# A change to a kernel

A Trainium2 kernel in Tile for eight cores. Each change is traced through the code before it is run; then its result is given, and at the end why.

## The inputs

From the reference program:

~~~python
kernel_name = 'mk_metaformer_d1_conv_nhwc512_r4_15d77f'
_drawn_inputs = setup_float32
def setup_float32(seed: int=0):
    np.random.seed(seed)
    _w = jnp.asarray
    def _rec_inputs():
        import jax
        import jax.numpy as jnp
        _gk = jax.random.key(0)
        x = -0.000125 + 0.9999 * jax.random.normal(jax.random.fold_in(_gk, 1), (16, 16, 16, 128), jnp.float32)
        return x
    x = _rec_inputs()
    def _L0_conv_setup():
        import jax, jax.numpy as jnp
        import numpy as np
        GROUPS = 8
        STRIDES = (1, 1)
        DILATION = (1, 1)
        key = jax.random.key(0)
        k1, k2, k3 = jax.random.split(key, 3)
        inputs = jax.random.normal(k1, (16, 16, 16, 128), dtype=jnp.float32)
        kernel = jax.random.normal(k2, (3, 3, 128 // GROUPS, 128), dtype=jnp.float32) * 0.05
        bias = jax.random.normal(k3, (128,), dtype=jnp.float32) * 0.05
        return {'inputs': inputs, 'kernel': kernel, 'bias': bias}
    _L0_conv_all = _L0_conv_setup()
    _L0_conv_in = {k: v for k, v in _L0_conv_all.items() if k in ('kernel', 'bias')}
    del _L0_conv_all
    def _L0_ffn_setup():
        import jax, jax.numpy as jnp
        import numpy as np
        B, S, D, H, E, K = (2, 512, 128, 256, 8, 2)
        def _moe(x, router_w, w_gate, w_up, w_down):
            bsz, seq, d = x.shape
            flat = x.reshape(-1, d)
            logits = flat @ router_w.T
            topk_vals, topk_idx = jax.lax.top_k(logits, K)
            topk_w = jax.nn.softmax(topk_vals, axis=-1)
            s = flat.shape[0]
            dense_w = jnp.zeros((s, E), dtype=flat.dtype).at[jnp.arange(s)[:, None], topk_idx].add(topk_w)
            g = jnp.einsum('sd,edh->esh', flat, w_gate)
            u = jnp.einsum('sd,edh->esh', flat, w_up)
            y = jnp.einsum('esh,ehd->esd', jax.nn.silu(g) * u, w_down)
            out = jnp.einsum('esd,se->sd', y, dense_w)
            return out.reshape(bsz, seq, d)
        key = jax.random.key(0)
        k1, k2, k3, k4, k5 = jax.random.split(key, 5)
        return {'x': jax.random.normal(k1, (B, S, D), dtype=jnp.float32), 'router_w': jax.random.normal(k2, (E, D), dtype=jnp.float32) * D ** (-0.5), 'w_gate': jax.random.normal(k3, (E, D, H), dtype=jnp.float32) * D ** (-0.5), 'w_up': jax.random.normal(k4, (E, D, H), dtype=jnp.float32) * D ** (-0.5), 'w_down': jax.random.normal(k5, (E, H, D), dtype=jnp.float32) * H ** (-0.5)}
    _L0_ffn_all = _L0_ffn_setup()
    _L0_ffn_in = {k: v for k, v in _L0_ffn_all.items() if k in ('router_w', 'w_gate', 'w_up', 'w_down')}
    del _L0_ffn_all
    return {'x': x, 'L0_conv_kernel': _L0_conv_in['kernel'], 'L0_conv_bias': _L0_conv_in['bias'], 'L0_ffn_router_w': _L0_ffn_in['router_w'], 'L0_ffn_w_gate': _L0_ffn_in['w_gate'], 'L0_ffn_w_up': _L0_ffn_in['w_up'], 'L0_ffn_w_down': _L0_ffn_in['w_down']}
def setup_float32(seed=0):
    import zlib
    import numpy as np
    out = dict(_drawn_inputs(seed))
    spreads = {}
    factors = {}
    for name, (base, spread) in spreads.items():
        noise = np.random.default_rng([zlib.crc32(name.encode()), seed]).standard_normal(out[name].shape)
        drawn = base * np.exp(spread * noise) if base else spread * noise
        out[name] = jnp.asarray(drawn.astype(out[name].dtype))
    for name, factor in factors.items():
        out[name] = (out[name] * factor).astype(out[name].dtype)
    return out
def setup_inputs():
    return {k: jnp.asarray(v).astype(jnp.bfloat16) for k, v in setup_float32(0).items()}
~~~

## The kernel

This version passes the check below.

~~~python
import concourse.bass as bass
from concourse import mybir
from concourse.libnrt import (
    PhysicalAddress,
    get_dma_mask_from_physical,
    logical_to_physical_core_id,
)
BF = mybir.dt.bfloat16
F32 = mybir.dt.float32
ACT = mybir.ActivationFunctionType
ALU = mybir.AluOpType
ENG = mybir.EngineType
NE = 8
NT = 4
NWARM = 5
def input_shard_spec():
    return {"x": (("core_a", "core_b", "hbm"), None, None, None)}
def kernel(tc, ins, outs):
    nc = tc.nc
    x, ck, cb = ins["x"], ins["L0_conv_kernel"], ins["L0_conv_bias"]
    rw, wg, wu, wd = (
        ins["L0_ffn_router_w"],
        ins["L0_ffn_w_gate"],
        ins["L0_ffn_w_up"],
        ins["L0_ffn_w_down"],
    )
    out = outs[0]
    with (
        tc.sbuf_pool(name="const", bufs=1) as const,
        tc.sbuf_pool(name="ffn", bufs=4) as ffn,
        tc.psum_pool(name="pm", bufs=2) as pm,
        tc.psum_pool(name="pg", bufs=2) as pg,
        tc.psum_pool(name="pu", bufs=2) as pu,
        tc.psum_pool(name="po", bufs=2) as po,
        tc.manual_schedule(engines={ENG.PE, ENG.DVE, ENG.Activation, ENG.Pool}),
    ):
        recv = const.tile([128, 8, NT, 128], BF, name="recv")
        res = const.tile([128, NT, 128], BF, name="res")
        kst = const.tile([128, 9, 128], BF, name="kst")
        warm = const.tile([128, 512], BF, name="warm")
        nc.vector.memset(warm[:], 0.0)
        xs = [const.tile([128, 2, 128], BF, name=f"xs{b}") for b in range(2)]
        xv = x.rearrange("b (t h) w c -> b (h w) t c", t=2)
        nc.sync.dma_start(out=xs[0][:, 0], in_=xv[0][:, 0])
        nc.scalar.dma_start(out=xs[0][:, 1], in_=xv[0][:, 1])
        nc.vector.memset(kst[:], 0.0)
        nc.scalar.dma_start(out=kst[0:16], in_=ck.rearrange("kh kw i o -> i (kh kw) o"))
        nc.sync.dma_start(out=xs[1][:], in_=xv[1])
        bias = const.tile([128, 128], BF, name="bias")
        nc.sync.dma_start(out=bias[:], in_=cb[:].partition_broadcast(128))
        rwT = const.tile([128, NE], BF, name="rwT")
        wgs = const.tile([128, NE, 256], BF, name="wgs")
        wus = const.tile([128, NE, 256], BF, name="wus")
        wds = const.tile([128, NE, 2, 128], BF, name="wds")
        wgv, wuv = wg.rearrange("e d h -> d e h"), wu.rearrange("e d h -> d e h")
        wdv = wd.rearrange("e (p c) d -> p e c d", c=2)
        nc.sync.dma_start(out=wgs[:, 0:2], in_=wgv[:, 0:2])
        with nc.allow_non_contiguous_dma("small transposed router load"):
            nc.sync.dma_start(out=rwT[:], in_=rw.rearrange("e d -> d e"))
        nc.sync.dma_start(out=wgs[:, 2:4], in_=wgv[:, 2:4])
        nc.sync.dma_start(out=wus[:, 0:4], in_=wuv[:, 0:4])
        nc.sync.dma_start(out=wds[:, 0:4], in_=wdv[:, 0:4])
        nc.sync.dma_start(out=wgs[:, 4:8], in_=wgv[:, 4:8])
        nc.sync.dma_start(out=wus[:, 4:8], in_=wuv[:, 4:8])
        nc.sync.dma_start(out=wds[:, 4:8], in_=wdv[:, 4:8])
        ident = const.tile([128, 128], BF, name="ident")
        avg = const.tile([128, 128], BF, name="avg")
        zsel = const.tile([128, 240], BF, name="zsel")
        shl = const.tile([128, 8, 16], BF, name="shl")
        shr = const.tile([128, 8, 16], BF, name="shr")
        xpad = [[const.tile([128, 288], BF, name=f"xpad{b}_{kw}") for kw in range(3)] for b in range(2)]
        eps1 = const.tile([128, 1], F32, name="eps1")
        eps2 = const.tile([128, 1], F32, name="eps2")
        scr = const.tile([128, 1], F32, name="scr")
        mhalf = const.tile([128, NT, 1], F32, name="mhalf")
        nc.vector.memset(eps1[:], 1e-6)
        nc.vector.memset(eps2[:], 1e-5)
        nc.vector.memset(mhalf[:], -0.5)
        nc.vector.memset(avg[:], 1.0 / 128)
        for b in range(2):
            for kw in range(3):
                nc.vector.memset(xpad[b][kw][:, 0:16], 0.0)
                nc.vector.memset(xpad[b][kw][:, 272:288], 0.0)
        nc.gpsimd.memset(zsel[:], 0.0)
        nc.gpsimd.affine_select(out=zsel[:], in_=zsel[:], compare_op=ALU.not_equal, fill=1.0,
                                base=112, pattern=[[-1, 240]], channel_multiplier=1)
        nc.gpsimd.memset(ident[:], 0.0)
        nc.gpsimd.affine_select(out=ident[:], in_=ident[:], compare_op=ALU.not_equal, fill=1.0,
                                base=0, pattern=[[-1, 128]], channel_multiplier=1)
        nc.gpsimd.memset(shl[:], 0.0)
        nc.gpsimd.memset(shr[:], 0.0)
        nc.gpsimd.affine_select(out=shl[:, :, 1:16], in_=shl[:, :, 1:16], compare_op=ALU.not_equal, fill=1.0,
                                base=0, pattern=[[-16, 8], [-1, 15]], channel_multiplier=1)
        nc.gpsimd.affine_select(out=shr[:, :, 0:15], in_=shr[:, :, 0:15], compare_op=ALU.not_equal, fill=1.0,
                                base=-1, pattern=[[-16, 8], [-1, 15]], channel_multiplier=1)
        perm = [shl[:].rearrange("p h w -> p (h w)"), ident[:], shr[:].rearrange("p h w -> p (h w)")]
        wps = pg.tile([128, 512], F32, name="wps", tag="pg")
        def warmup(n, cols=512):
            for _ in range(n):
                nc.tensor.matmul(wps[:, 0:cols], lhsT=warm[:, 0:128], rhs=warm[:, 0:cols], start=True, stop=True)
        kbd = const.tile([128, 9, 128], BF, name="kbd")
        def build_kernel():
            pools = [(po, "po"), (po, "po"), (pu, "pu")]
            for r, (pool, tag) in enumerate(pools):
                kps = pool.tile([128, 3, 128], F32, name=f"kps{r}", tag=tag)
                for g in range(8):
                    nc.tensor.matmul(kps[:, :, 16 * g : 16 * g + 16], lhsT=zsel[:, 112 - 16 * g : 240 - 16 * g],
                                     rhs=kst[:, 3 * r : 3 * r + 3, 16 * g : 16 * g + 16], start=True, stop=True)
                nc.scalar.copy(kbd[:, 3 * r : 3 * r + 3], kps[:])
        def small(name, n=1):
            return const.tile([128, n], F32, name=name)
        xh = [const.tile([128, 2, 128], BF, name=f"xh{b}") for b in range(2)]
        def ln1_stats(b):
            st = const.tile([128, 2, 6], F32, name=f"st1_{b}")
            mv = const.tile([128, 2, 2], F32, name=f"mv1_{b}")
            sd = const.tile([128, 2, 1], F32, name=f"sd1_{b}")
            for t in range(2):
                nc.vector.bn_stats(out=st[:, t], in_=xs[b][:, t])
            for t in range(2):
                nc.vector.bn_aggr(out=mv[:, t], in_=st[:, t])
            nc.scalar.activation(sd[:], mv[:, :, 1:2], ACT.Sqrt, bias=eps1[:])
            return mv, sd
        def ln1_norm(b, mv, sd, eng):
            rs = const.tile([128, 2, 1], F32, name=f"rs1_{b}")
            nc.vector.reciprocal(rs[:], sd[:])
            for t in range(2):
                eng.tensor_scalar(out=xh[b][:, t], in0=xs[b][:, t], scalar1=mv[:, t, 0:1],
                                        scalar2=rs[:, t, 0:1], op0=ALU.subtract, op1=ALU.mult)
        def transposes(b):
            pts = {kw: pool.tile([128, 256], BF, name=f"pt{kw}", tag=tag)
                   for kw, pool, tag in ((1, pm, "pm"), (0, pg, "pg"), (2, pu, "pu"))}
            for t in range(2):
                for kw in (1, 0, 2):
                    nc.tensor.transpose(pts[kw][:, 128 * t : 128 * t + 128], xh[b][:, t], perm[kw])
            return pts
        def xpad_copy(b, pts, kw, copy):
            copy(xpad[b][kw][:, 16:272], pts[kw][:])
        tt = [const.tile([128, 128], F32, name=f"tt{i}") for i in range(NT)]
        th = [const.tile([128, 128], BF, name=f"th{i}") for i in range(NT)]
        thT = [const.tile([128, 128], BF, name=f"thT{i}") for i in range(NT)]
        ths = [const.tile([128, NE, 128], BF, name=f"ths{i}") for i in range(NT)]
        wdg = [const.tile([128, NE, 128], BF, name=f"wdg{i}") for i in range(NT)]
        def conv(i, pool, tag):
            b, t = divmod(i, 2)
            cps = pool.tile([128, 128], F32, name="cps", tag=tag)
            nc.tensor.matmul(cps[:], lhsT=avg[:], rhs=bias[:], start=True, stop=False)
            ks = [(kh, kw) for kw in (1, 0, 2) for kh in range(3)]
            for kh, kw in ks:
                r0 = 8 * t + kh
                nc.tensor.matmul(cps[:], lhsT=xpad[b][kw][:, 16 * r0 : 16 * r0 + 128],
                                 rhs=kbd[:, 3 * kh + kw], start=False, stop=((kh, kw) == ks[-1]))
            return cps
        def residual(i, cps):
            b, t = divmod(i, 2)
            nc.vector.scalar_tensor_tensor(out=tt[i][:], in0=cps[:], scalar=0.0, in1=xs[b][:, t],
                                           op0=ALU.max, op1=ALU.add)
        mv2 = const.tile([128, NT, 2], F32, name="mv2")
        rs2 = const.tile([128, NT, 1], F32, name="rs2")
        def ln2_stats(i):
            st = small(f"st2_{i}", 6)
            nc.vector.bn_stats(out=st[:], in_=tt[i][:])
            return st
        def ln2_aggr(i, st):
            nc.vector.bn_aggr(out=mv2[:, i], in_=st[:])
        def ln2_sqrt(i):
            nc.scalar.activation(rs2[:, i], mv2[:, i, 1:2], ACT.Sqrt, bias=eps2[:])
        def ln2_pow(lo, hi):
            nc.gpsimd.tensor_scalar(out=rs2[:, lo:hi], in0=mv2[:, lo:hi, 1:2], scalar1=1e-5, scalar2=None, op0=ALU.add)
            nc.gpsimd.tensor_tensor(out=rs2[:, lo:hi], in0=rs2[:, lo:hi], in1=mhalf[:, lo:hi], op=ALU.pow)
        def ln2_norm(i, eng):
            eng.tensor_scalar(out=th[i][:], in0=tt[i][:], scalar1=mv2[:, i, 0:1],
                              scalar2=rs2[:, i, 0:1], op0=ALU.subtract, op1=ALU.mult)
        def tok_t(i, copy):
            pt2 = pm.tile([128, 128], BF, name="pt2", tag="pm")
            nc.tensor.transpose(pt2[:], th[i][:], ident[:])
            copy(thT[i][:], pt2[:])
        def logits(i):
            lg = pm.tile([128, NE], F32, name="lg", tag="pm")
            nc.tensor.matmul(lg[:], lhsT=thT[i][:], rhs=rwT[:], start=True, stop=True)
            return lg
        def route(i, lg):
            top, nsm, mk, tz = small(f"top{i}", 8), small(f"nsm{i}"), small(f"mk{i}", NE), small(f"tz{i}", NE)
            nc.vector.max(out=top[:], in_=lg[:])
            nc.vector.tensor_scalar(out=mk[:], in0=lg[:], scalar1=top[:, 1:2], scalar2=0.5,
                                    op0=ALU.is_ge, op1=ALU.mult)
            nc.vector.tensor_scalar(out=nsm[:], in0=top[:, 0:1], scalar1=top[:, 1:2], scalar2=-0.5,
                                    op0=ALU.add, op1=ALU.mult)
            nc.scalar.activation(tz[:], lg[:], ACT.Tanh, bias=nsm[:])
            return tz, mk
        def weights(i, tz, mk):
            w = const.tile([128, NE], BF, name=f"w{i}")
            nc.vector.scalar_tensor_tensor(out=w[:], in0=tz[:], scalar=1.0, in1=mk[:],
                                           op0=ALU.add, op1=ALU.mult)
            return w
        def diag(i, w, step):
            for e in range(0, NE, step):
                nc.gpsimd.affine_select(
                    out=wdg[i][:, e : e + step], in_=w[:, e : e + step].unsqueeze(2).broadcast_to([128, step, 128]),
                    compare_op=ALU.is_equal, fill=0.0, base=0, pattern=[[0, step], [-1, 128]], channel_multiplier=1)
        def scaled(i, e, n, copy):
            sp = pm.tile([128, 4, 128], F32, name="sp", tag="pm")
            for j in range(n):
                nc.tensor.matmul(sp[:, j], lhsT=th[i][:], rhs=wdg[i][:, e + j], start=True, stop=True)
            copy(ths[i][:, e : e + n], sp[:, 0:n])
        ysb = const.tile([128, NE, 128], BF, name="ysb")
        ops, gq, uq, hq, yq = {}, {}, {}, {}, {}
        def gate(s):
            i, p = divmod(s, 4)
            gps = pg.tile([128, 2, 2, 128], F32, name="gps", tag="pg")
            for j in range(2):
                for c in range(2):
                    nc.tensor.matmul(gps[:, j, c], lhsT=wgs[:, 2 * p + j, c::2], rhs=thT[i][:], start=True, stop=True)
            sg = ffn.tile([128, 2, 2, 128], BF, name="sg")
            nc.scalar.activation(sg[:], gps[:], ACT.Silu)
            gq[s] = sg
        def up(s):
            i, p = divmod(s, 4)
            ups = pu.tile([128, 2, 2, 128], F32, name="ups", tag="pu")
            for j in range(2):
                e = 2 * p + j
                rhs = ths[i][:, e] if i else thT[i][:]
                for c in range(2):
                    nc.tensor.matmul(ups[:, j, c], lhsT=wus[:, e, c::2], rhs=rhs, start=True, stop=True)
            uq[s] = ups
        def hid(s):
            h = ffn.tile([128, 2, 2, 128], BF, name="h")
            nc.vector.tensor_tensor(out=h[:], in0=gq.pop(s)[:], in1=uq.pop(s)[:], op=ALU.mult)
            hq[s] = h
        def down(s):
            i, p = divmod(s, 4)
            h = hq.pop(s)
            if i == 0:
                if p % 2 == 0:
                    yq[p // 2] = pm.tile([128, 4, 128], F32, name="yps", tag="pm")
                for j in range(2):
                    for c in range(2):
                        nc.tensor.matmul(yq[p // 2][:, 2 * (p % 2) + j], lhsT=h[:, j, c], rhs=wds[:, 2 * p + j, c],
                                         start=(c == 0), stop=(c == 1))
                if p % 2:
                    nc.scalar.copy(ysb[:, 2 * p - 2 : 2 * p + 2], yq[p // 2][:])
                return
            if p == 0:
                ops[i] = po.tile([128, 128], F32, name="ops", tag="po")
            for j in range(2):
                for c in range(2):
                    nc.tensor.matmul(ops[i][:], lhsT=h[:, j, c], rhs=wds[:, 2 * p + j, c],
                                     start=(p == 0 and j == 0 and c == 0), stop=(p == 3 and j == 1 and c == 1))
            if p == 3:
                nc.vector.tensor_tensor(out=res[:, i], in0=tt[i][:], in1=ops[i][:], op=ALU.add)
        def combine():
            ops[0] = po.tile([128, 128], F32, name="ops", tag="po")
            for e in range(NE):
                nc.tensor.matmul(ops[0][:], lhsT=wdg[0][:, e], rhs=ysb[:, e], start=(e == 0), stop=(e == NE - 1))
            nc.vector.tensor_tensor(out=res[:, 0], in0=tt[0][:], in1=ops[0][:], op=ALU.add)
        vcopy, acopy = nc.vector.tensor_copy, nc.scalar.copy
        ov = out.rearrange("(r b) (t h) w c -> (h w) r (b t) c", b=2, t=2)
        groups = [(0, 2), (2, 3), (3, 4)]
        def exchange(cc, q):
            lo, hi = groups[q]
            for arm in tc.SwitchCoreId([ENG.Pool, ENG.SP], n=128):
                rank = arm.logical % 8
                if rank == 0:
                    if q == 0:
                        cc.wait_entry_barrier(synchronizes=[recv[:]])
                    nc.sync.dma_start(out=ov[:, 0, lo:hi], in_=res[:, lo:hi])
                    inc = sum(
                        get_dma_mask_from_physical(
                            logical_to_physical_core_id(arm.logical + r), arm.pa.phys
                        ).bit_count()
                        for r in range(1, 8)
                    )
                    cc.wait_inc(cc.sems[q], inc, acquire=[recv[:, 1:8, lo:hi]])
                    for i in range(lo, hi):
                        nc.sync.dma_start(out=ov[:, 1:8, i], in_=recv[:, 1:8, i])
                else:
                    dst = PhysicalAddress.from_phys(
                        logical_to_physical_core_id(arm.logical - rank), node_id=arm.node_id_4
                    )
                    cc.remote_dma(
                        recv[:, rank, lo:hi], res[:, lo:hi], remote_sem=cc.sems[q],
                        pid=dst.pnc, routing_id=dst.rid,
                        dma_engine_mask=get_dma_mask_from_physical(arm.pa.phys, dst.phys),
                    )
        with tc.collective(replica_groups=[list(range(8))], shared_outs=[recv[:]], sems=3) as cc:
            warmup(NWARM)
            dve, pool = nc.vector, nc.gpsimd
            n0 = ln1_stats(0)
            build_kernel()
            ln1_norm(0, *n0, dve)
            warmup(2, 256)
            pt = transposes(0)
            n1 = ln1_stats(1)
            warmup(3, 128)
            xpad_copy(0, pt, 1, vcopy)
            xpad_copy(0, pt, 0, acopy)
            xpad_copy(0, pt, 2, vcopy)
            c0 = conv(0, pm, "pm")
            ln1_norm(1, *n1, dve)
            residual(0, c0)
            st0 = ln2_stats(0)
            pt = transposes(1)
            ln2_aggr(0, st0)
            c1 = conv(1, po, "po")
            xpad_copy(1, pt, 0, acopy)
            xpad_copy(1, pt, 1, vcopy)
            ln2_sqrt(0)
            nc.scalar.activation(scr[:], eps1[:], ACT.Silu)
            nc.vector.reciprocal(rs2[:, 0], rs2[:, 0])
            xpad_copy(1, pt, 2, vcopy)
            ln2_norm(0, dve)
            residual(1, c1)
            c2 = conv(2, po, "po")
            tok_t(0, vcopy)
            st1 = ln2_stats(1)
            gate(0)
            up(0)
            lg = logits(0)
            gate(1)
            ln2_aggr(1, st1)
            ln2_pow(1, 2)
            residual(2, c2)
            c3 = conv(3, po, "po")
            st2 = ln2_stats(2)
            rt = route(0, lg)
            ln2_aggr(2, st2)
            hid(0)
            up(1)
            residual(3, c3)
            ln2_norm(1, dve)
            st3 = ln2_stats(3)
            w0 = weights(0, *rt)
            diag(0, w0, 4)
            ln2_aggr(3, st3)
            ln2_pow(2, 4)
            hid(1)
            tok_t(1, vcopy)
            gate(2)
            up(2)
            lg = logits(1)
            down(0)
            rt = route(1, lg)
            hid(2)
            w1 = weights(1, *rt)
            diag(1, w1, 4)
            ln2_norm(2, pool)
            ln2_norm(3, pool)
            gate(3)
            up(3)
            down(1)
            hid(3)
            gate(4)
            down(2)
            scaled(1, 0, 4, acopy)
            nxt = {}
            def extra(s):
                if s == 4:
                    scaled(1, 4, 4, acopy)
                    combine()
                    tok_t(2, acopy)
                    nxt["lg2"] = logits(2)
                if s == 5:
                    rt = route(2, nxt["lg2"])
                    diag(2, weights(2, *rt), 4)
                if s == 6:
                    tok_t(3, acopy)
                    nxt["lg3"] = logits(3)
                if s == 7:
                    scaled(2, 0, 4, acopy)
                    rt = route(3, nxt["lg3"])
                    diag(3, weights(3, *rt), 4)
                if s == 8:
                    scaled(2, 4, 4, acopy)
                if s == 10:
                    scaled(3, 0, 4, acopy)
                    exchange(cc, 0)
                if s == 12:
                    scaled(3, 4, 4, acopy)
                if s == 14:
                    exchange(cc, 1)
            for s in range(4, 16):
                if s + 1 < 16:
                    gate(s + 1)
                up(s)
                hid(s)
                if s == 4:
                    down(3)
                elif s > 5:
                    down(s - 2)
                extra(s)
            down(14)
            down(15)
            exchange(cc, 2)
~~~

## The check

Each version is built for the chip and then run in the instruction-level simulator with its race detector on. The run must end, and the outputs must be finite and agree with the reference within bounds. A version can fail by a data race, a semaphore race, a deadlock, NaN or inf, wrong values, a read of memory that it has not written, or a refusal by the build. The simulator fills memory that was never written with NaN and refuses most reads of bytes that still belong to an earlier tile. Tile gives a tile its slot at its first write; tiles of one tag take their slots in the order in which the code first writes them, while other ready work may be reordered; a deadlock over slots is found when the kernel is built.

## Change 1, to the kernel above

~~~diff
--- before.py
+++ after.py
@@ -13,6 +13,7 @@
 NE = 8
 NT = 4
 NWARM = 5
+PRE = (3,)
 def input_shard_spec():
     return {"x": (("core_a", "core_b", "hbm"), None, None, None)}
 def kernel(tc, ins, outs):
@@ -38,14 +39,15 @@
         res = const.tile([128, NT, 128], BF, name="res")
         kst = const.tile([128, 9, 128], BF, name="kst")
         warm = const.tile([128, 512], BF, name="warm")
-        nc.vector.memset(warm[:], 0.0)
         xs = [const.tile([128, 2, 128], BF, name=f"xs{b}") for b in range(2)]
         xv = x.rearrange("b (t h) w c -> b (h w) t c", t=2)
+        nc.vector.memset(kst[:, 0:5], 0.0)
+        nc.gpsimd.memset(kst[:, 5:9], 0.0)
+        nc.vector.memset(warm[:], 0.0)
         nc.sync.dma_start(out=xs[0][:, 0], in_=xv[0][:, 0])
-        nc.scalar.dma_start(out=xs[0][:, 1], in_=xv[0][:, 1])
-        nc.vector.memset(kst[:], 0.0)
-        nc.scalar.dma_start(out=kst[0:16], in_=ck.rearrange("kh kw i o -> i (kh kw) o"))
-        nc.sync.dma_start(out=xs[1][:], in_=xv[1])
+        nc.sync.dma_start(out=xs[0][:, 1], in_=xv[0][:, 1])
+        nc.scalar.dma_start(out=xs[1][:], in_=xv[1])
+        nc.sync.dma_start(out=kst[0:16], in_=ck.rearrange("kh kw i o -> i (kh kw) o"))
         bias = const.tile([128, 128], BF, name="bias")
         nc.sync.dma_start(out=bias[:], in_=cb[:].partition_broadcast(128))
         rwT = const.tile([128, NE], BF, name="rwT")
@@ -202,7 +204,7 @@
             for j in range(n):
                 nc.tensor.matmul(sp[:, j], lhsT=th[i][:], rhs=wdg[i][:, e + j], start=True, stop=True)
             copy(ths[i][:, e : e + n], sp[:, 0:n])
-        ysb = const.tile([128, NE, 128], BF, name="ysb")
+        ysb = [const.tile([128, NE, 128], BF, name=f"ysb{i}") for i in range(2)]
         ops, gq, uq, hq, yq = {}, {}, {}, {}, {}
         def gate(s):
             i, p = divmod(s, 4)
@@ -218,7 +220,7 @@
             ups = pu.tile([128, 2, 2, 128], F32, name="ups", tag="pu")
             for j in range(2):
                 e = 2 * p + j
-                rhs = ths[i][:, e] if i else thT[i][:]
+                rhs = ths[i][:, e] if i in PRE else thT[i][:]
                 for c in range(2):
                     nc.tensor.matmul(ups[:, j, c], lhsT=wus[:, e, c::2], rhs=rhs, start=True, stop=True)
             uq[s] = ups
@@ -229,7 +231,7 @@
         def down(s):
             i, p = divmod(s, 4)
             h = hq.pop(s)
-            if i == 0:
+            if i not in PRE:
                 if p % 2 == 0:
                     yq[p // 2] = pm.tile([128, 4, 128], F32, name="yps", tag="pm")
                 for j in range(2):
@@ -237,7 +239,7 @@
                         nc.tensor.matmul(yq[p // 2][:, 2 * (p % 2) + j], lhsT=h[:, j, c], rhs=wds[:, 2 * p + j, c],
                                          start=(c == 0), stop=(c == 1))
                 if p % 2:
-                    nc.scalar.copy(ysb[:, 2 * p - 2 : 2 * p + 2], yq[p // 2][:])
+                    nc.scalar.copy(ysb[i % 2][:, 2 * p - 2 : 2 * p + 2], yq[p // 2][:])
                 return
             if p == 0:
                 ops[i] = po.tile([128, 128], F32, name="ops", tag="po")
@@ -247,11 +249,13 @@
                                      start=(p == 0 and j == 0 and c == 0), stop=(p == 3 and j == 1 and c == 1))
             if p == 3:
                 nc.vector.tensor_tensor(out=res[:, i], in0=tt[i][:], in1=ops[i][:], op=ALU.add)
-        def combine():
-            ops[0] = po.tile([128, 128], F32, name="ops", tag="po")
-            for e in range(NE):
-                nc.tensor.matmul(ops[0][:], lhsT=wdg[0][:, e], rhs=ysb[:, e], start=(e == 0), stop=(e == NE - 1))
-            nc.vector.tensor_tensor(out=res[:, 0], in0=tt[0][:], in1=ops[0][:], op=ALU.add)
+        def combine(i, lo, hi):
+            if lo == 0:
+                ops[i] = po.tile([128, 128], F32, name="ops", tag="po")
+            for e in range(lo, hi):
+                nc.tensor.matmul(ops[i][:], lhsT=wdg[i][:, e], rhs=ysb[i % 2][:, e], start=(e == 0), stop=(e == NE - 1))
+            if hi == NE:
+                nc.vector.tensor_tensor(out=res[:, i], in0=tt[i][:], in1=ops[i][:], op=ALU.add)
         vcopy, acopy = nc.vector.tensor_copy, nc.scalar.copy
         ov = out.rearrange("(r b) (t h) w c -> (h w) r (b t) c", b=2, t=2)
         groups = [(0, 2), (2, 3), (3, 4)]
@@ -311,82 +315,82 @@
             residual(1, c1)
             c2 = conv(2, po, "po")
             tok_t(0, vcopy)
+            gate(0)
             st1 = ln2_stats(1)
-            gate(0)
-            up(0)
-            lg = logits(0)
-            gate(1)
             ln2_aggr(1, st1)
             ln2_pow(1, 2)
             residual(2, c2)
-            c3 = conv(3, po, "po")
-            st2 = ln2_stats(2)
-            rt = route(0, lg)
-            ln2_aggr(2, st2)
-            hid(0)
-            up(1)
-            residual(3, c3)
-            ln2_norm(1, dve)
-            st3 = ln2_stats(3)
-            w0 = weights(0, *rt)
-            diag(0, w0, 4)
-            ln2_aggr(3, st3)
-            ln2_pow(2, 4)
-            hid(1)
-            tok_t(1, vcopy)
-            gate(2)
-            up(2)
-            lg = logits(1)
-            down(0)
-            rt = route(1, lg)
-            hid(2)
-            w1 = weights(1, *rt)
-            diag(1, w1, 4)
-            ln2_norm(2, pool)
-            ln2_norm(3, pool)
-            gate(3)
-            up(3)
-            down(1)
-            hid(3)
-            gate(4)
-            down(2)
-            scaled(1, 0, 4, acopy)
-            nxt = {}
-            def extra(s):
+            lgs, sts, rts = {}, {}, {}
+            def pe_extra(s):
+                if s == 0:
+                    lgs[0] = logits(0)
+                if s == 1:
+                    tok_t(1, acopy)
+                if s == 2:
+                    lgs[1] = logits(1)
                 if s == 4:
-                    scaled(1, 4, 4, acopy)
-                    combine()
                     tok_t(2, acopy)
-                    nxt["lg2"] = logits(2)
                 if s == 5:
-                    rt = route(2, nxt["lg2"])
-                    diag(2, weights(2, *rt), 4)
+                    lgs[2] = logits(2)
+                    combine(0, 0, 4)
                 if s == 6:
                     tok_t(3, acopy)
-                    nxt["lg3"] = logits(3)
+                    combine(0, 4, 8)
                 if s == 7:
-                    scaled(2, 0, 4, acopy)
-                    rt = route(3, nxt["lg3"])
-                    diag(3, weights(3, *rt), 4)
-                if s == 8:
-                    scaled(2, 4, 4, acopy)
+                    lgs[3] = logits(3)
+                if s == 9:
+                    combine(1, 0, 4)
                 if s == 10:
+                    combine(1, 4, 8)
                     scaled(3, 0, 4, acopy)
+                if s == 11:
                     exchange(cc, 0)
                 if s == 12:
                     scaled(3, 4, 4, acopy)
+                if s == 13:
+                    combine(2, 0, 4)
                 if s == 14:
+                    combine(2, 4, 8)
+                if s == 15:
                     exchange(cc, 1)
-            for s in range(4, 16):
+            def dve_extra(s):
+                if s == 0:
+                    ln2_norm(1, dve)
+                    sts[2] = ln2_stats(2)
+                if s == 1:
+                    rts[0] = route(0, lgs[0])
+                    residual(3, c3)
+                    ln2_aggr(2, sts[2])
+                    sts[3] = ln2_stats(3)
+                if s == 2:
+                    diag(0, weights(0, *rts[0]), 4)
+                    ln2_aggr(3, sts[3])
+                    ln2_pow(2, 4)
+                    ln2_norm(2, pool)
+                    ln2_norm(3, pool)
+                if s == 3:
+                    rts[1] = route(1, lgs[1])
+                if s == 4:
+                    diag(1, weights(1, *rts[1]), 4)
+                if s == 6:
+                    rts[2] = route(2, lgs[2])
+                if s == 7:
+                    diag(2, weights(2, *rts[2]), 4)
+                if s == 8:
+                    rts[3] = route(3, lgs[3])
+                if s == 9:
+                    diag(3, weights(3, *rts[3]), 4)
+            for s in range(16):
                 if s + 1 < 16:
                     gate(s + 1)
                 up(s)
+                if s == 0:
+                    c3 = conv(3, po, "po")
                 hid(s)
-                if s == 4:
-                    down(3)
-                elif s > 5:
+                if s >= 2:
                     down(s - 2)
-                extra(s)
+                dve_extra(s)
+                pe_extra(s)
             down(14)
             down(15)
             exchange(cc, 2)
~~~

### Trace

1. Diff by hunk.
 - New constant `PRE = (3,)`.
 - Prologue: the `kst` memset is split, DVE on `[:, 0:5]` and Pool on `[:, 5:9]`. The `warm` memset moves after it. The `xs[0]` second half and `kst[0:16]` loads go to SP, and `xs[1]` goes to ACT.
 - `ysb` becomes two tiles, indexed `i % 2`.
 - `up` uses `ths[i]` only for i=3. `down` takes the `yps` (tag pm) path for i=0,1,2.
 - `combine(i, lo, hi)` is split in halves, on tag po.
 - The main body becomes one 16-trip loop with `dve_extra` then `pe_extra`. `scaled` remains only for i=3. The exchanges for q=0 and q=1 move to s=11 and s=15.

2. `kst` coverage. Does every byte get a writer before `build_kernel` reads it? Columns 0..4 and 5..8 make all 9, over 128 partitions. The DMA then overwrites partitions 0..15 of all 9, matching `(kh kw)` = 9. The memsets are traced before the DMA, so Tile records write-after-write from both engines, and the matmul with `rhs=kst[...]` follows all three. Both memsets write SBUF, which is legal for Pool. The `warm` memset still precedes `warmup(NWARM)` in the code.

3. `xs` loads: `xs[0][:, 0]`, `xs[0][:, 1]` and `xs[1][:]` all have a DMA before `ln1_stats`. These are plain copies on SP and ACT, which HWDGE may issue, and nothing casts.

4. Method for deadlock. Four engines run in code order, so an instruction can only be stuck if it needs something later in the code. For a slot, that means one whose last access comes later. The slots are tabulated below, and so are producers before consumers.

5. Tag pm, two slots.
 - Before the loop, `pt1` (b=1) is released by `xpad_copy(1, pt, 1, vcopy)`, and `pt2` of token tile 0 by its `vcopy`.
 - s=0: lg0 is written. s=1: `route(0)` in `dve_extra` reads lg0 fully, then pt2_1 is written and copied.
 - s=2: `down(0)` opens yps A, and `logits(1)` takes the second slot. Live: 2.
 - s=3: `down(1)` finishes and copies A, and `route(1)` finishes lg1. Live: 0.
 - s=4: `down(2)` opens B, and pt2_2 is written and copied. s=5: `down(3)` copies B, and lg2 is written.
 - s=6: `down(4)` opens a tile while lg2 is live (2). `route(2)` in `dve_extra(6)` ends lg2 before `tok_t(3)` asks for a slot in `pe_extra(6)`.
 - s=7: `down(5)` copies, and lg3 is written. s=8: `down(6)` opens (2 live), and `route(3)` ends lg3. s=9: `down(7)` copies.
 - s=10: `down(8)` opens, `scaled(3, 0)` takes and frees a slot. s=11: copy. s=12: `down(10)` and `scaled(3, 4)` do the same. s=13: copy.
 Never three live, and every release sits earlier in the code.

6. Tag po, two slots. c1 ends at `residual(1, c1)` and c2 at `residual(2, c2)`, both before c3 at s=0. c3 ends at `residual(3, c3)` at s=1. ops[0] spans s=5..6, ops[1] spans s=9..10, and ops[2] opens at s=13. At s=14 `down(12)` opens ops[3] in the other slot, then `combine(2, 4, 8)` closes ops[2]. Maximum two.

7. Tags pg and pu, and the ffn pool. `gate(s+1)` writes pg and its Silu on ACT follows at once. `up(s)` is consumed by `hid(s)` in the same trip. sg has at most two live: s and s+1. h at trip s holds s, s-1 and s-2 until `down(s - 2)`, which is 3 of 4. The dictionary pops match: down runs 0..13 in the loop, then 14 and 15.

8. Does splitting `combine` or interleaving groups spoil an accumulation? `start=(e == 0)` and `stop=(e == NE - 1)` use the absolute e, so the second half (e=4..7) keeps adding. Between halves, PE writes pm, pg, pu banks and, for ops[2], the other po bank. A `first_mm` clears bits only in its own 2 KiB bank, as the Trainium skill's PSUM page states. Within one yps bank (4×128 fp32 = 2 KiB) each j column group finishes with c=1 before the next start. The clear touches bits, not data, so the completed columns survive.

9. Producers before consumers for `ysb` and `wdg`.
 - combine(0): the first half at s=5 needs `ysb[0][:, 0:4]`, copied in `down(1)` at s=3. The second half at s=6 needs `[:, 4:8]` from `down(3)` at s=5. wdg[0] comes at s=2.
 - combine(1): halves at s=9 and s=10 need `down(5)` at s=7 and `down(7)` at s=9. wdg[1] comes at s=4.
 - combine(2): halves at s=13 and s=14 need `down(9)` at s=11 and `down(11)` at s=13. wdg[2] comes at s=7. ysb[0] is reused only from s=11, after combine(0) read it at s=5..6, and Tile tracks that write-after-read.
 The copy index `2 * p - 2 : 2 * p + 2` gives 0:4 for p=1 and 4:8 for p=3.

10. Token tile 3 still uses the pre-scaled path. wdg[3] is made at s=9. `scaled(3, 0)` at s=10 fills ths[3] experts 0..3, read by `up(12)` and `up(13)`. `scaled(3, 4)` at s=12 fills 4..7, read by `up(14)` and `up(15)`. ths[1] and ths[2] are now neither written nor read, as ths[0] was.

11. LN2 chain. `ln2_aggr(1)` and `ln2_pow(1, 2)` precede the loop, and `ln2_norm(1, dve)` at s=0 feeds `tok_t(1)` at s=1, ahead of `gate(4)` at s=3. tt[3] is written at s=1 from c3. st2 is aggregated at s=1 and st3 at s=2, then `ln2_pow(2, 4)` and the two Pool norms follow at s=2. thT[2] comes at s=4 before `gate(8)` at s=7, and thT[3] at s=6 before `gate(12)` at s=11. The Pool operands are all SBUF tiles. `c3` and `lgs` are bound before the closures read them.

12. Could a DVE read and the ACT Tanh on one `lg` bank, or a PE write beside a reader, collide? The orderings come from Tile's same-bank tracking, and each PSUM tile owns a bank. Every DVE instruction has at most one PSUM tensor input; `combine` adds `tt[i]` (SBUF) to `ops[i]`.

13. Exchange. q=0 sends res 0:2 at s=11; res[:, 0] is written at s=6 and res[:, 1] at s=10. q=1 at s=15 sends res[:, 2], written at s=14. q=2 comes after `down(15)`. Each q keeps its own `cc.sems[q]` and its increment sum is unchanged. Rank 0 may block Pool from s=11, but the last Pool compute is `diag(3)` at s=9, so no computation depends on a blocked queue. The other ranks wait for no data from rank 0.

14. Values. For i=1 and 2, weights now apply after the down projection: Σ_e w_e·y_e, equal in exact arithmetic to scaling the up input. The bf16 rounding of `ysb` is the kind tile 0 already takes. SBUF grows 2 KiB from a small total.

15. Weighing: no fault was found. The riskiest new access is the pm slot for `tok_t(3)` at s=6, with yps and lg2 both live. It is closed by `rts[2] = route(2, lgs[2])` running in `dve_extra` before `pe_extra`. The forecast is a pass.

Verdict before the run: it passes the check (chance of passing: 90 in 100).

### Result

The version passed the check.

## Why change 1 passed

A near version deadlocked:

~~~text
concourse.bass_interp.DeadlockException: Deadlock detected!
Tile pt2_552 (needed by I-553, InstMatmult from kernel.py::177) is waiting for a slot of tag 'pm' of pool 'pm' (bufs=2); all of that tag's slots are held by lg_526, yps_547.
If the tiles on a line above must be live at the same time, raise bufs= for their tag or give some of them another tag.
Core 0, ins I-554, InstTensorCopy from kernel.py::178 deadlocked waiting for instruction I-553, InstMatmult from kernel.py::177 to complete in instruction I-554
Core 0, ins I-555, InstMatmult from kernel.py::256 deadlocked waiting for instruction I-553, InstMatmult from kernel.py::177 to start in instruction I-555
[cut]
~~~

From that version to this one:

~~~diff
--- before.py
+++ after.py
@@ -340,11 +340,12 @@
                     lgs[3] = logits(3)
                 if s == 9:
-                    scaled(3, 0, 4, acopy)
                     combine(1, 0, 4)
                 if s == 10:
                     combine(1, 4, 8)
+                    scaled(3, 0, 4, acopy)
                 if s == 11:
+                    exchange(cc, 0)
+                if s == 12:
                     scaled(3, 4, 4, acopy)
-                    exchange(cc, 0)
                 if s == 13:
                     combine(2, 0, 4)
@@ -376,6 +377,7 @@
                 if s == 7:
                     diag(2, weights(2, *rts[2]), 4)
+                if s == 8:
                     rts[3] = route(3, lgs[3])
-                if s == 8:
+                if s == 9:
                     diag(3, weights(3, *rts[3]), 4)
             for s in range(16):
@@ -388,6 +390,6 @@
                 if s >= 2:
                     down(s - 2)
+                dve_extra(s)
                 pe_extra(s)
-                dve_extra(s)
             down(14)
             down(15)
~~~

Two `pm` slots carry the `yps`, `lg`, `pt2` and `sp` tiles. The tightest trip is s=6: `down(4)` opens a `yps` tile while lg2, written at s=5, is still unread, and `tok_t(3, acopy)` then wants a third slot. The line that keeps this right is `dve_extra(s)` placed before `pe_extra(s)`. `rts[2] = route(2, lgs[2])` comes first, and its two DVE reads and Tanh free lg2's slot before the transpose needs it. The `yps` slot cannot serve, because `down(5)` copies it only at s=7.

The near version called `pe_extra(s)` first. Its message names a `pt2` tile waiting on tag `pm` with both slots held by `lg_526` and `yps_547`. By count, s=6 is the first trip where those two tiles are held when `tok_t` runs. The queued matmul I-555 behind I-553 is likely the first of `combine(0, 4, 8)`. PE could not reach `down(5)`. lg2's readers run on DVE and ACT, but each stood behind work that waits for PE: the Tanh behind the `acopy` of that same `pt2` tile, and the two DVE reads behind the final add of `combine(0, 4, 8)`. The engines are under `tc.manual_schedule`, so that order was not rearranged.

The rule comes from the message and the stated slot behaviour: a first write needs a free slot, and when all of its tag's slots are held, none ever frees if each of them has a reader queued, in its engine's fixed order, behind an instruction that itself waits for that first write. The remaining `pm` trips peak at two live tiles, and `po` does too.

The trace in hindsight. The forecast was right. Step 5 decided it: it counted `yps` and lg2 at s=6 and closed the third demand with `route(2)` in `dve_extra(6)`, exactly the placement whose reversal deadlocked. Recounting the `pm`, `po` and `ysb` trips gives the trace's numbers.

Step 13 leaned on a guess in "Rank 0 may block Pool from s=11": `cc.wait_inc` by default executes nothing and holds no engine, and the internals of `wait_entry_barrier` are not printed. Its conclusion does not depend on that, since `diag(3)` at s=9 is the last Pool compute.

The result settles the slot doubts, which the build decides, and, for the simulator, the bf16 rounding of `ysb` in step 14; it settles nothing else about a chip.

To carry over. When per-trip work under a manual schedule is regrouped into helper calls, count the live tiles of each PSUM tag at every first write, and check that the last reader freeing the needed slot is issued earlier in the code, including across the order of the helpers.
